# A change to a kernel

A Trainium2 kernel in raw Bass. Each change is traced through the code before it is run; then its result is given, and at the end why.

## The inputs

The reference program's inputs, by name, type and shape:

~~~text
x: float32 [12500, 160]
src: int32 [212500]
dst: int32 [212500]
edge_attr_3: float32 [212500, 3]
edge_attr_4: float32 [212500, 4]
edge_attr_64: float32 [212500, 64]
node_vec1: float32 [12500, 1]
L0_gnn_ln1_w0: float32 [64]
L0_gnn_ln1_b0: float32 [64]
L0_gnn_ln1_w1: float32 [32]
L0_gnn_ln2_w0: float32 [64]
L0_gnn_ln2_b0: float32 [64]
L0_gnn_ln2_w1: float32 [32]
L0_gnn_msrc_ws: float32 [64, 64]
L0_gnn_msrc_wv: float32 [32, 32]
L0_gnn_mdst_ws: float32 [64, 64]
L0_gnn_mdst_bs: float32 [64]
L0_gnn_mdst_wv: float32 [32, 32]
L0_gnn_rw1: float32 [64, 64]
L0_gnn_rb1: float32 [64]
L0_gnn_rg1: float32 [64]
L0_gnn_rbe1: float32 [64]
L0_gnn_rw2: float32 [64, 64]
L0_gnn_rb2: float32 [64]
L0_gnn_rg2: float32 [64]
L0_gnn_rbe2: float32 [64]
L0_gnn_rw3: float32 [64, 224]
L0_gnn_roff: float32 [224]
L0_gnn_lin_ws: float32 [96, 128]
L0_gnn_lin_bs: float32 [128]
L0_gnn_lin_wv: float32 [128, 32]
L0_gnn_alpha_dot: float32 [8, 8]
L0_gnn_proj_ws: float32 [64, 64]
L0_gnn_proj_bs: float32 [64]
L0_gnn_proj_wv: float32 [32, 32]
L0_gnn_f1_ws: float32 [64, 192]
L0_gnn_f1_bs: float32 [192]
L0_gnn_f1_wv: float32 [32, 64]
L0_gnn_f2_ws: float32 [128, 64]
L0_gnn_f2_bs: float32 [64]
L0_gnn_f2_wv: float32 [64, 32]
L1_gnn_lin1_ws: float32 [64, 64]
L1_gnn_lin1_wv: float32 [32, 32]
L1_gnn_fc_w1: float32 [64, 64]
L1_gnn_fc_w2: float32 [64, 224]
L1_gnn_sc_ws: float32 [64, 96]
L1_gnn_sc_wv: float32 [32, 32]
L1_gnn_lin2_ws: float32 [96, 96]
L1_gnn_lin2_wv: float32 [128, 32]
~~~

## The kernel

This version passes the check below. Parts that the changes do not touch are left out, as marked.

~~~python
from contextlib import ExitStack
import numpy as np
import concourse.bass as bass
from concourse import mybir
F32 = mybir.dt.float32
I32 = mybir.dt.int32
BF16 = mybir.dt.bfloat16
ALU = mybir.AluOpType
ACT = mybir.ActivationFunctionType
AX = mybir.AxisListType
P = 128
Q = 32
NODES, EDGES = 12500, 212500
S, V, D = 64, 32, 3
VD = V * D
# ... lines 16 to 18 left out
TILES = -(-EDGES // P)
BLOCKS = -(-NODES // P)
UNIT = 4
ITER = 2 * UNIT
ITERS = -(-(TILES + BLOCKS - 1) // ITER)
STEPS = ITERS * ITER
STEP_COLS = -(-(STEPS + 2 * ITER) // P)
TABLE = STEP_COLS * P
NB = 7
NODE_ITERS = BLOCKS // NB
assert NODE_ITERS * NB == BLOCKS
EPS = 1e-5
# ... lines 31 to 36 stand in the diff
PAIR_TABLE = PAIR_COLS * P
TABLES = "natural_log_exp_and_others"
SILU_TABLES = "silu_and_others"
KEYED = HEADS + 1
MSG = FEAT + HEADS
CHAN = 2 * S + VD + V + VD
CONV_ROW = S + 4 * V
REC = 6
AGG_A, AGG_B = S + VD + V + P, 2 * P
AGG = AGG_A + AGG_B
# ... lines 47 to 53 left out
class Arena:
# ... lines 55 to 58 left out
    def sb(self, name, shape, dt=F32):
        return self.ctx.enter_context(self.nc.sbuf_tensor(f"{self.tag}_{name}", shape, dt))
    def banks(self):
        return self.ctx.enter_context(self.nc.psum_tensor(f"{self.tag}_banks", [P, 8, 512], F32))
    def sem(self, name):
        self.sems.append(self.nc.alloc_semaphore(f"{self.tag}_{name}"))
        return self.sems[-1]
# ... lines 66 to 68 left out
class Chain:
    def __init__(self, engine, sem, turn=0, per=0):
        self.engine, self.sem, self.base, self.n, self.per = engine, sem, turn * per, 0, per
    def link(self, ins):
        self.n += 1
        ins.then_inc(self.sem, 1)
        self.engine.wait_ge(self.sem, self.base + self.n)
    def close(self):
        assert self.n == self.per, (self.n, self.per)
def hold(engine, passed, *waits):
    for s, value in waits:
        engine.wait_ge(s, value)
    engine.sem_inc(passed, 1)
def load_kron(eng, done, dst, row, col, w):
    k, m = w.shape
    for d in range(D):
        eng.dma_start(dst[row + d:row + D * k:D, col + d:col + D * m:D], w,
                      allow_slow_non_contiguous=True).then_inc(done, 16)
    return D * 16
def load_planes(eng, done, dst, col, w, planes):
    k, m = w.shape
    for n, d in enumerate(planes):
        eng.dma_start(dst[d:D * k:D, col + n * m:col + n * m + m], w).then_inc(done, 16)
    return len(planes) * 16
def row_of(v):
    return v.rearrange("(a n) -> a n", a=1)
def col_of(v):
# ... lines 96 to 102 stand in the diff
        bi = a.sb("bi", [P, 2, tiles], I32)
        bf = a.sb("bf", [P, 2, tiles])
        count = a.sb("count", [P, tiles])
        upto = a.sb("upto", [P, tiles])
        start = a.sb("start", [P, tiles])
        shift = a.sb("shift", [P, tiles])
        dshift = a.sb("dshift", [P, tiles])
        ones = a.sb("ones", [P, tiles])
# ... lines 111 to 118 stand in the diff
        with nc.Block() as block:
            @block.sync
            def _(sp):
                sp.dma_start(di[:, 0, :], spread(dst_first)).then_inc(loaded, 16)
                sp.dma_start(di[:, 1, :], spread(dst_last)).then_inc(loaded, 16)
                sp.wait_ge(table_done, 1)
                for n, where in enumerate((step_tile, step_block)):
                    sp.dma_start(where.rearrange("(c p) -> p c", p=P), ti[:, n, :],
                                 allow_slow_non_contiguous=True).then_inc(stored, 16)
                sp.dma_start(step_base.rearrange("(c p) -> p c", p=P), tf[:, 2, :],
                             allow_slow_non_contiguous=True).then_inc(stored, 16)
                sp.wait_ge(stored, 48)
            @block.gpsimd
            def _(pool):
                nc.gpsimd.iota(si[:, :], pattern=[[P, cols]], base=0, channel_multiplier=1).then_inc(numbered, 1)
            @block.vector
            def _(dve):
                v = nc.vector
                c = Chain(dve, counted)
                v.memset(ones[:, :], 1.0)
# ... lines 139 to 145 stand in the diff
                c.link(v.scalar_tensor_tensor(count[:, :], bf[:, 1, :], 1.0, bf[:, 0, :], ALU.add, ALU.subtract))
                c.link(v.tensor_tensor_scan(upto[:, :], ones[:, :], count[:, :], 0.0, ALU.mult, ALU.add))
                c.link(v.tensor_tensor(start[:, :], upto[:, :], count[:, :], ALU.subtract))
                c.link(v.tensor_tensor(shift[:, :], bf[:, 0, :], start[:, :], ALU.subtract))
                v.tensor_copy(dshift[:, 0:1], shift[:, 0:1])
# ... lines 151 to 164 stand in the diff
    c.link(v.tensor_scalar(mu[:, :], mu[:, :], -1.0 / S, None, ALU.mult))
    c.link(v.tensor_tensor(cs[:, :, 0:S], x[:, :, 0:S], bc(mu[:, :], 2, S), ALU.add))
    v.tensor_tensor(sq[:, :, 0:S], cs[:, :, 0:S], cs[:, :, 0:S], ALU.mult)
    c.link(v.tensor_tensor(sq[:, :, S:FEAT], x[:, :, S:FEAT], x[:, :, S:FEAT], ALU.mult))
    v.tensor_reduce(stat[:, 0, :], sq[:, :, 0:S], AX.X, ALU.add)
# ... lines 170 to 187 left out
        cols = slice(b % 4 * P, b % 4 * P + P)
# ... lines 189 to 191 left out
def turned(banks, rows, first):
    for n, cols in enumerate((4 * P, (NB - 4) * P)):
        yield banks[0:rows, first + n, 0:cols], slice(n * 4 * P, n * 4 * P + cols)
# ... lines 195 to 199 left out
def phase_nodes_in(nc, x, w, src_table, dst_feat):
    with ExitStack() as ctx:
# ... lines 202 to 219 left out
        (cleared, ident_ready, zeroed, weights, x_ready, summed, rooted, normed, turned_pe, turned_sb, mapped,
         dst_kept, src_kept, stored, dve_chain, act_chain, sp_passed) = (a.sem(n) for n in (
             "cleared", "ident_ready", "zeroed", "weights", "x_ready", "summed", "rooted", "normed", "turned_pe",
             "turned_sb", "mapped", "dst_kept", "src_kept", "stored", "dve_chain", "act_chain", "sp_passed"))
        xr = x.rearrange("(i j p) f -> i p j f", j=NB, p=P)
        tr = src_table.rearrange("(i j p) f -> i p j f", j=NB, p=P)
        with nc.Block() as block:
# ... lines 227 to 231 left out
            def _(sp):
# ... lines 233 to 244 left out
                with sp.Fori(0, NODE_ITERS) as i:
                    sp.dma_start(xb[:, :, :], xr[i]).then_inc(x_ready, 16)
                    hold(sp, sp_passed, (src_kept, i + 1))
                    sp.dma_start(tr[i], out[:, :, :]).then_inc(stored, 16)
                    hold(sp, sp_passed, (stored, 16 * i + 16))
            @block.vector
            def _(dve):
                v = nc.vector
                v.memset(dst_feat[:, BLOCKS, :], 0.0)
                with dve.Fori(0, NODE_ITERS) as i:
# ... lines 255 to 261 left out
                    for b in range(NB):
                        p = banks[:, (4 + b) % 8, :]
                        v.tensor_tensor(dst_feat[:, bass.ds(i * NB + b, 1), 0:S].rearrange("p a f -> p (a f)"),
                                        p[:, S:2 * S], bias[:, :], ALU.add)
                        last = v.tensor_copy(dst_feat[:, bass.ds(i * NB + b, 1), S:FEAT].rearrange("p a f -> p (a f)"),
# ... lines 267 to 303 left out
def phase_edges(nc, attention, x_table, esT, src_dst, geometry, step_tile, step_block, step_base, w,
# ... lines 305 to 313 left out
    with ExitStack() as ctx:
# ... lines 315 to 330 left out
        tiles_sb = a.sb("tiles_sb", [1, TABLE], I32)
        blocks_sb = a.sb("blocks_sb", [1, TABLE], I32)
# ... lines 333 to 335 left out
        idx = [a.sb(f"idx{h}", [P, UNIT, 2], I32) for h in range(2)]
# ... lines 337 to 357 left out
        names = ("cleared ident_ready zeroed weights prepared tables prep_chain es_landed x_done v_done sq_done "
                 "log_done rs_done xn_done z_done e_done u_done r_done h_done df_done rel_done oh_done "
                 "ohT_done oht_done val_done key_done gsq_done glen_done glog_done gr_done yx_done m_done madd_done w_done "
                 "wev_done p_done dot_done cross_done prod_done bt_done bev_done lin_done act_post ty_done "
                 "ea_done u2_done r2_done sl_done ad_done post_done agg_done acc_done first_ready sp_passed pool_passed").split()
        sem = {n: a.sem(n) for n in names}
        (cleared, ident_ready, zeroed, weights, prepared, tables, prep_chain, es_landed, x_done, v_done, sq_done,
         log_done, rs_done, xn_done, z_done, e_done, u_done, r_done, h_done, df_done, rel_done, oh_done,
         ohT_done, oht_done, val_done, key_done, gsq_done, glen_done, glog_done, gr_done, yx_done, m_done, madd_done, w_done,
         wev_done, p_done, dot_done, cross_done, prod_done, bt_done, bev_done, lin_done, act_post, ty_done,
         ea_done, u2_done, r2_done, sl_done, ad_done, post_done, agg_done, acc_done, first_ready, sp_passed, pool_passed) = (sem[n] for n in names)
        idx_landed = [a.sem(f"idx_landed{h}") for h in range(2)]
        geo_landed = [a.sem(f"geo_landed{h}") for h in range(2)]
        src_landed = [a.sem(f"src_landed{h}") for h in range(2)]
        msg_stored = [a.sem(f"msg_stored{h}") for h in range(2)]
        key_stored = [a.sem(f"key_stored{h}") for h in range(2)]
# ... lines 374 to 377 left out
        with nc.Block() as block:
            @block.sync
            def _(sp):
                def load(dst, source, slow=False):
                    sp.dma_start(dst, source, allow_slow_non_contiguous=slow).then_inc(weights, 16)
                    n_weights[0] += 16
                sp.dma_start(tiles_sb[:, :], row_of(step_tile)).then_inc(tables, 16)
                sp.dma_start(blocks_sb[:, :], row_of(step_block)).then_inc(tables, 16)
                sp.dma_start(base[:, :], spread(step_base)).then_inc(tables, 16)
                if attention:
                    for h in range(2):
                        sp.dma_start(dummy[:, 0:1], row_of(step_base)[:, 0:1]).then_inc(msg_stored[h], 16)
                        sp.wait_ge(msg_stored[h], 16)
                        sp.dma_start(dummy[:, 0:1], row_of(step_base)[:, 0:1]).then_inc(key_stored[h], 16)
# ... lines 392 to 394 left out
                for h in range(2):
                    r = slice(h * S, h * S + S)
                    load(w_last[r, :], w["w_last"])
                    for n in range(layers):
                        load(net[n][r, r], w["net"][n])
                    if attention:
                        for n in range(2):
                            for col, name in enumerate(("rb", "rg", "rbe")):
                                load(net_cols[r, n, col:col + 1], col_of(w[name][n]))
                if attention:
                    for n in range(2):
                        load(rb_rows[:, n, :], spread(w["rb"][n]))
                load(w_a[0:S, V:V + ls], w["lin_ws"][0:S, :])
                load(w_a[S:2 * S, 0:V], w["lin_wv"][0:S, :])
                load(w_b[VD:P, 0:ls], w["lin_ws"][S:S + V, :])
# ... lines 410 to 418 left out
                sp.sem_inc(first_ready, 1)
                def tile_of(step):
                    return sp.value_load(tiles_sb[0:1, bass.ds(step, 1)], min_val=0, max_val=TILES - 1)
                def load_es(j):
                    for u in range(ITER):
                        t = tile_of(ITER * j + u)
                        sp.dma_start(es[u // UNIT * S:u // UNIT * S + S, u % UNIT * P:u % UNIT * P + P],
                                     esT[bass.ds(t, 1), :, :].rearrange("a r p -> (a r) p")).then_inc(es_landed, 16)
# ... lines 427 to 438 left out
                def store(k, h):
                    hold(sp, sp_passed, (post_done, k + 1))
                    sp.dma_start(messages[:, bass.ds(UNIT * k, UNIT), :], msg[h][:, :, :]).then_inc(msg_stored[h], 16)
                    sp.dma_start(keyed[:, bass.ds(UNIT * k, UNIT), :], key[h][:, :, :]).then_inc(key_stored[h], 16)
# ... lines 443 to 448 left out
                with sp.Fori(0, ITERS) as i:
                    for h in range(2):
# ... lines 451 to 453 left out
                        load_half(k, h, wait_idx, lambda: hold(sp, sp_passed, (prod_done, k - 1)))
# ... lines 455 to 496 left out
            def _(pe):
# ... lines 498 to 508 left out
                def turn_onehot(k, h):
                    pe.wait_ge(oh_done, k + 1)
# ... lines 511 to 563 left out
                def aggregate(k, h):
                    pe.wait_ge(post_done, k + 1)
                    pe.wait_ge(acc_done, UNIT * k + 1)
# ... lines 567 to 605 left out
            def _(act):
# ... lines 607 to 645 left out
                def channels_out(k):
                    for c, rows in enumerate((P, P, VD)):
                        act.wait_ge(bt_done, 3 * k + c + 1)
                        s.activation(chT[0:rows, c, :], banks[0:rows, BT + c % 2, :], ACT.Copy).then_inc(bev_done, 1)
# ... lines 650 to 698 left out
            def _(dve):
# ... lines 700 to 729 left out
                else:
# ... lines 731 to 740 left out
                    v.memset(sums[:, :, :], 0.0).then_inc(acc_done, 1)
                v.memset(rowsum[:, :, :], 0.0).then_inc(prepared, 1)
                def one_hots(k, h, i):
# ... lines 744 to 746 left out
                    v.tensor_tensor(rel[:, :], dstf[:, :], base[:, bass.ds(UNIT * k, UNIT)], ALU.subtract).then_inc(rel_done, 1)
                    dve.wait_ge(rel_done, k + 1)
                    for u in range(UNIT):
                        last = v.tensor_scalar(onehot[h][:, u * P:u * P + P], number[:, :], rel[:, u:u + 1], None, ALU.is_equal)
                    last.then_inc(oh_done, 1)
                    if attention:
                        v.tensor_scalar(valid[:, 0, :], rel[:, :], 0.0, None, ALU.is_ge).then_inc(val_done, 1)
                        dve.wait_ge(val_done, 2 * k + 1)
                        v.scalar_tensor_tensor(valid[:, 1, :], rel[:, :], float(P - 1), valid[:, 0, :],
                                               ALU.is_le, ALU.mult).then_inc(val_done, 1)
# ... lines 757 to 796 left out
                def products(k, h):
# ... lines 798 to 802 left out
                    v.tensor_tensor(p0[:, :, :, :], mv, bc(y[:, :, 0:3], 2, V), ALU.mult).then_inc(p_done, 1)
                    v.tensor_tensor(p1[:, :, :, :], mv, bc(y[:, :, 1:4], 2, V), ALU.mult)
                    v.tensor_tensor(p2[:, :, :, :], mv, bc(y[:, :, 2:5], 2, V), ALU.mult).then_inc(p_done, 1)
                    dve.wait_ge(p_done, 2 * k + 2)
                    v.tensor_reduce(dot[:, :, :], p0[:, :, :, :], AX.X, ALU.add).then_inc(dot_done, 1)
                    dve.wait_ge(dot_done, k + 1)
# ... lines 809 to 860 left out
                def accumulate(k):
                    bs = [dve.value_load(blocks_sb[0:1, bass.ds(UNIT * k + u, 1)], min_val=0, max_val=BLOCKS)
                          for u in range(UNIT)]
                    for u in range(UNIT):
                        if u % 2 == 0:
                            dve.wait_ge(agg_done, 2 * k + u // 2 + 1)
                        at = sums[:, bass.ds(bs[u], 1), :].rearrange("p a f -> p (a f)")
                        dve.wait_ge(acc_done, UNIT * k + u + 1)
                        v.tensor_tensor(at, at, banks[:, (BM, BV)[u // 2], u % 2 * mcols:u % 2 * mcols + mcols],
                                        ALU.add).then_inc(acc_done, 1)
# ... lines 871 to 913 left out
def phase_softmax(nc, keyed):
    L = STEPS
    with ExitStack() as ctx:
# ... lines 917 to 928 left out
        (cleared, ident_ready, edge_set, loaded, chain, ends_ready, ends_turned, carried, enter_turned, shifted,
         exped, stored) = (a.sem(n) for n in (
             "cleared", "ident_ready", "edge_set", "loaded", "chain", "ends_ready", "ends_turned", "carried",
             "enter_turned", "shifted", "exped", "stored"))
        rows = keyed.rearrange("(q l) f -> q l f", l=L)
        with nc.Block() as block:
# ... lines 935 to 939 left out
            def _(sp):
                sp.dma_start(kd[:, :, :], rows).then_inc(loaded, 16)
# ... lines 942 to 947 left out
                sp.dma_start(rows, kd[:, :, :]).then_inc(stored, 16)
                sp.wait_ge(stored, 16)
# ... lines 950 to 1000 left out
def phase_attend(nc, messages, keyed, step_block, step_base, sums):
    BANK = 3
    with ExitStack() as ctx:
# ... lines 1004 to 1007 left out
        blocks_sb = a.sb("blocks_sb", [1, TABLE], I32)
# ... lines 1009 to 1013 left out
        (tables, numbered, rel_done, oh_done, wm_done, agg_done, acc_done, sp_passed) = (a.sem(n) for n in (
            "tables", "numbered", "rel_done", "oh_done", "wm_done", "agg_done", "acc_done", "sp_passed"))
        landed = [a.sem(f"landed{h}") for h in range(2)]
        view = keyed.rearrange("(s p) f -> p s f", p=P)
        with nc.Block() as block:
            @block.sync
            def _(sp):
                sp.dma_start(blocks_sb[:, :], row_of(step_block)).then_inc(tables, 16)
                sp.dma_start(base[:, :], spread(step_base)).then_inc(tables, 16)
                def load(j, h):
                    sp.dma_start(msg[h][:, :, :], messages[:, bass.ds(ITER * j, ITER), :]).then_inc(landed[h], 16)
                    sp.dma_start(kd[h][:, :, :], view[:, bass.ds(ITER * j, ITER), :]).then_inc(landed[h], 16)
# ... lines 1026 to 1054 left out
            def _(pe):
                t = nc.tensor
                def aggregate(j, h):
                    pe.wait_ge(oh_done, j + 1)
                    pe.wait_ge(wm_done, j + 1)
                    if not isinstance(j, int):
                        pe.wait_ge(acc_done, ITER * (j - 1))
# ... lines 1062 to 1071 left out
            def _(dve):
                v = nc.vector
                def one_hots(j, h, i):
# ... lines 1075 to 1077 left out
                    v.scalar_tensor_tensor(rel[h][:, :], kd[h][:, :, HEADS], -1.0, base[:, bass.ds(ITER * j, ITER)],
                                           ALU.add, ALU.subtract).then_inc(rel_done, 1)
                    dve.wait_ge(rel_done, j + 1)
                    for u in range(ITER):
                        last = v.tensor_scalar(onehot[h][:, u, :], number[:, :], rel[h][:, u:u + 1], None, ALU.is_equal)
                    last.then_inc(oh_done, 1)
                def accumulate(j, h):
                    dve.wait_ge(agg_done, j + 1)
                    for u in range(ITER):
                        b = dve.value_load(blocks_sb[0:1, bass.ds(ITER * j + u, 1)], min_val=0, max_val=BLOCKS)
                        at = sums[:, bass.ds(b, 1), :].rearrange("p a f -> p (a f)")
                        dve.wait_ge(acc_done, ITER * j + u + 1)
                        v.tensor_tensor(at, at, banks[:, 3 * h + u // BANK, u % BANK * MSG:u % BANK * MSG + MSG],
                                        ALU.add).then_inc(acc_done, 1)
                dve.wait_ge(tables, 32)
                dve.wait_ge(numbered, 1)
                v.memset(sums[:, :, :], 0.0).then_inc(acc_done, 1)
                one_hots(0, 0, 0)
                with dve.Fori(0, ITERS // 2 - 1) as i:
                    one_hots(2 * i + 1, 1, i)
                    accumulate(2 * i, 0)
                    one_hots(2 * i + 2, 0, i + 1)
                    accumulate(2 * i + 1, 1)
                one_hots(ITERS - 1, 1, ITERS // 2 - 1)
                accumulate(ITERS - 2, 0)
                accumulate(ITERS - 1, 1)
def phase_nodes_mid(nc, x, attr, w, w1, sums, x_mid, src_table):
# ... lines 1105 to 1107 left out
    with ExitStack() as ctx:
# ... lines 1109 to 1116 left out
        attr_sb = a.sb("attr_sb", [P, BLOCKS])
# ... lines 1118 to 1124 left out
        names = ("cleared ident_ready zeroed weights x_ready chain achain ns_done turned1 out1 projected summed rooted "
                 "normed turned2 out2 mapped ffs_done exped gated turned3 out3 mapped2 summed2 rooted2 xl_done turned4 "
                 "out4 mapped3 h_done stored sp_passed").split()
        sem = {n: a.sem(n) for n in names}
        xr, xo, tr = (q.rearrange("(i j p) f -> i p j f", j=NB, p=P) for q in (x, x_mid, src_table))
        q = lambda n: sem[n]
        wait = lambda e, n, i: e.wait_ge(sem[n], i + 1)
# ... lines 1132 to 1136 left out
        with nc.Block() as block:
# ... lines 1138 to 1144 left out
            def _(sp):
# ... lines 1146 to 1165 left out
                with sp.Fori(0, NODE_ITERS) as i:
                    sp.dma_start(xb[:, :, :], xr[i]).then_inc(q("x_ready"), 16)
                    hold(sp, q("sp_passed"), (q("xl_done"), i + 1))
                    sp.dma_start(xo[i], out[:, :, :]).then_inc(q("stored"), 16)
                    hold(sp, q("sp_passed"), (q("h_done"), i + 1))
                    sp.dma_start(tr[i], ho[:, :, :]).then_inc(q("stored"), 16)
                    hold(sp, q("sp_passed"), (q("stored"), 32 * (i + 1)))
            @block.vector
            def _(dve):
                v = nc.vector
                dve.wait_ge(q("weights"), 16 * W)
                v.tensor_scalar(l1_s[:, :], l1_s[:, :], float(S) ** -0.5, None, ALU.mult)
                v.tensor_scalar(l1_v[:, :], l1_v[:, :], float(V) ** -0.5, None, ALU.mult)
                with dve.Fori(0, NODE_ITERS) as i:
                    c = Chain(dve, q("chain"), i, 22)
                    dve.wait_ge(q("x_ready"), 16 * (i + 1))
                    su = sums[:, bass.ds(i * NB, NB), :]
                    c.link(v.tensor_scalar(den[:, :, :], su[:, :, FEAT:MSG], 1e-12, None, ALU.add))
                    c.link(v.reciprocal(den[:, :, :], den[:, :, :]))
                    v.tensor_copy(at[:, :], attr_sb[:, bass.ds(i * NB, NB)])
# ... lines 1186 to 1233 left out
            def _(act):
# ... lines 1235 to 1244 left out
                with act.Fori(0, NODE_ITERS) as i:
# ... lines 1246 to 1258 left out
                    for first, dst, rows in ((0, sT, P), (2, vT, VD), (4, v2T, VD)):
                        for p, cols in turned(banks, rows, first):
                            last = s.activation(dst[0:rows, cols], p, ACT.Copy)
# ... lines 1262 to 1308 left out
def phase_conv(nc, x_table, esT, record, step_tile, step_block, step_base, w1, agg):
    T = 2 * PAIR_ITER
# ... lines 1311 to 1313 left out
    with ExitStack() as ctx:
# ... lines 1315 to 1318 left out
        tiles_sb, blocks_sb = a.sb("tiles_sb", [1, PAIR_TABLE], I32), a.sb("blocks_sb", [1, PAIR_TABLE], I32)
        base, keep = a.sb("base", [P, PAIR_TABLE]), a.sb("keep", [P, PAIR_TABLE])
        es = [a.sb(f"es{h}", [P, PAIR_ITER * P]) for h in range(2)]
        hid = [a.sb(f"hid{h}", [P, PAIR_ITER * P]) for h in range(2)]
        rec = [a.sb(f"rec{h}", [P, T, REC], I32) for h in range(2)]
        src = [a.sb(f"src{h}", [P, T, 2, CONV_ROW]) for h in range(2)]
        dstf, rel, keep4 = a.sb("dstf", [P, T]), a.sb("rel", [P, T]), [a.sb(f"keep4{h}", [P, PAIR_ITER]) for h in range(2)]
        onehot = [a.sb(f"onehot{h}", [P, T, P]) for h in range(2)]
# ... lines 1327 to 1339 stand in the diff
        geo = [r[:, :, 2:REC].bitcast(F32) for r in rec]
        pairs = esT.rearrange("(s u) r p -> s (u r) p", u=2)
        rows = agg.rearrange("(b p) f -> b p f", p=P)
        W = 2 * (1 + 4)
        with nc.Block() as block:
            @block.sync
            def _(sp):
# ... lines 1347 to 1353 stand in the diff
                    r = slice(h * S, h * S + S)
                    sp.dma_start(net[r, r], w1["fc_w1"]).then_inc(weights, 16)
                    sp.dma_start(w_last[r, 0:S], fc2[:, S:2 * S]).then_inc(weights, 16)
                    sp.dma_start(w_last[r, S:2 * S], fc2[:, 0:S]).then_inc(weights, 16)
# ... lines 1358 to 1365 stand in the diff
                            .then_inc(rec_landed[h], 16)
                        sp.dma_start(es[h][:, n * P:n * P + P],
                                     pairs[bass.ds(t, 1), :, :].rearrange("a r p -> (a r) p")).then_inc(es_landed[h], 16)
                load(0, 0)
                load(1, 1)
                with sp.Fori(0, PAIR_ITERS // 2) as i:
                    for h in range(2):
# ... lines 1373 to 1389 stand in the diff
                g.iota(number[:, :], pattern=[[1, P]], base=0, channel_multiplier=0,
                       allow_small_or_imprecise_dtypes=True).then_inc(numbered, 1)
                g.memset(net[:, :], 0.0).then_inc(zeroed, 1)
                def gather(h, turn):
                    hold(pool, pool_passed, (rec_landed[h], 16 * PAIR_ITER * (turn + 1)))
                    for u in range(T):
                        g.indirect_dma_start(out=src[h][:, u, 0, :], out_offset=None, in_=x_table[:, :],
                                             in_offset=bass.IndirectOffsetOnAxis(ap=rec[h][:, u, 0:1], axis=0))\
                            .then_inc(src_landed[h], 16)
                gather(0, 0)
                with pool.Fori(0, PAIR_ITERS // 2) as i:
                    for h in range(2):
                        it = 2 * i + h
                        pool.wait_ge(prod_done, PAIR_ITER * it + 1)
                        gather(1 - h, i + h)
                pool.wait_ge(src_landed[0], 16 * T * (PAIR_ITERS // 2 + 1))
                pool.wait_ge(src_landed[1], 16 * T * (PAIR_ITERS // 2))
            @block.tensor
            def _(pe):
                t = nc.tensor
                def net_map(it, h, turn):
                    pe.wait_ge(es_landed[h], 16 * PAIR_ITER * (turn + 1))
# ... lines 1412 to 1421 left out
                def aggregate(g, h, n, it):
                    first, second = BA + 2 * (n % 2), BA + 2 * (n % 2) + 1
                    pe.wait_ge(prod_done, g + 2)
                    pe.wait_ge(oh_done, it + 1)
                    pe.wait_ge(soh_done, it + 1)
                    pe.wait_ge(acc_done, 2 * g + 2)
# ... lines 1428 to 1441 left out
                pe.sem_inc(agg_done, 2)
# ... lines 1443 to 1445 left out
                with pe.Fori(0, PAIR_ITERS // 2) as i:
                    for h in range(2):
                        it = 2 * i + h
                        net_map(it + 1, 1 - h, i + h)
                        for n in range(PAIR_ITER):
                            g = PAIR_ITER * it + n
                            if n < PAIR_ITER - 1:
# ... lines 1453 to 1457 left out
            def _(act):
# ... lines 1459 to 1463 left out
                def scale_onehots(it, h):
                    act.wait_ge(oh_done, it + 1)
                    if not isinstance(it, int):
                        act.wait_ge(agg_done, 2 + 2 * PAIR_ITER * (it - 1))
# ... lines 1468 to 1471 left out
                    last.then_inc(soh_done, 1)
                def scale_sources(it, h, turn):
# ... lines 1474 to 1477 left out
                    last.then_inc(src0_done, 1)
# ... lines 1479 to 1481 left out
                with act.Fori(0, PAIR_ITERS // 2) as i:
# ... lines 1483 to 1488 left out
            def _(dve):
                v = nc.vector
                def one_hots(it, h, turn):
                    dve.wait_ge(rec_landed[h], 16 * PAIR_ITER * (turn + 1))
                    if not isinstance(it, int):
                        dve.wait_ge(agg_done, 2 + 2 * PAIR_ITER * (it - 1))
                        dve.wait_ge(soh_done, it)
                        dve.wait_ge(acc_done, 4 + 2 * PAIR_ITER * (it - 1))
                    v.tensor_copy(keep4[h][:, :], keep[:, bass.ds(PAIR_ITER * it, PAIR_ITER)])
                    v.tensor_copy(dstf[:, :], rec[h][:, :, 1]).then_inc(dst_done, 1)
                    dve.wait_ge(dst_done, it + 1)
                    v.tensor_tensor(rel[:, :].rearrange("p (s u) -> p s u", u=2), dstf[:, :].rearrange("p (s u) -> p s u", u=2),
                                    bc(base[:, bass.ds(PAIR_ITER * it, PAIR_ITER)], 2, 2), ALU.subtract).then_inc(rel_done, 1)
                    dve.wait_ge(rel_done, it + 1)
                    v.tensor_tensor(onehot[h][:, :, :], bc(number[:, :], 1, T), bc(rel[:, :], 2, P), ALU.is_equal)\
                        .then_inc(oh_done, 1)
                def dots(it, h, turn):
                    dve.wait_ge(src_landed[h], 16 * T * (turn + 1))
                    v.tensor_tensor(p0[:, :, :, :], src[h][:, :, 0, S:FEAT].rearrange("p u (d c) -> p u d c", d=D),
                                    bc(geo[h][:, :, 1:1 + D], 3, V), ALU.mult).then_inc(p_done, 1)
                    dve.wait_ge(p_done, it + 1)
                    v.tensor_tensor(dot[h][:, :, :], p0[:, :, 0, :], p0[:, :, 1, :], ALU.add).then_inc(half_done, 1)
                    dve.wait_ge(half_done, it + 1)
                    v.tensor_tensor(dot[h][:, :, :], dot[h][:, :, :], p0[:, :, 2, :], ALU.add).then_inc(dot_done, 1)
                def products(g, h, n, it):
# ... lines 1514 to 1516 left out
                    dve.wait_ge(src0_done, it + 1)
                    dve.wait_ge(dot_done, it + 1)
# ... lines 1519 to 1524 left out
                                    x[:, :, 1, S:FEAT].rearrange("p u (d c) -> p u d c", d=D), ALU.mult)
                    w5 = bc(w[:, :, 2 * S + 2 * V:WN], 2, 2)
                    for k in range(2):
                        v.tensor_tensor(out[:, :, 4 * V * k:4 * V * k + 2 * V].rearrange("p u (d c) -> p u d c", d=2), w5,
                                        x[:, :, 0, S + 2 * V * k:S + 2 * V * k + 2 * V].rearrange("p u (d c) -> p u d c", d=2),
# ... lines 1530 to 1539 stand in the diff
                                               ALU.mult, ALU.add).then_inc(acc_done, 1)
                dve.sem_inc(prod_done, 1)
# ... lines 1542 to 1549 stand in the diff
                v.tensor_scalar(w_last[:, 0:2 * S + V], w_last[:, 0:2 * S + V], f, None, ALU.mult)
                v.tensor_scalar(w_last[:, 2 * S + V:2 * S + 2 * V], w_last[:, 2 * S + V:2 * S + 2 * V], f * 3.0 ** -0.5, None, ALU.mult)
                v.tensor_scalar(w_last[:, 2 * S + 2 * V:WN], w_last[:, 2 * S + 2 * V:WN], f * 2.0 ** -0.5, None, ALU.mult)\
                    .then_inc(scaled_w, 1)
                dve.wait_ge(prep, 1)
                dve.wait_ge(numbered, 1)
# ... lines 1556 to 1558 left out
                with dve.Fori(0, PAIR_ITERS // 2) as i:
                    for h in range(2):
                        it = 2 * i + h
                        for n in range(PAIR_ITER):
                            g = PAIR_ITER * it + n
                            if n < PAIR_ITER - 1:
                                products(g + 1, h, n + 1, it)
                            else:
# ... lines 1567 to 1573 stand in the diff
    M = S + V + VD
    CHUNKS = ((0, S + 2 * V), (S + 2 * V, AGG_A - P), (AGG_A - P, AGG_A), (AGG_A, AGG_A + P), (AGG_A + P, AGG))
    PARTS = len(CHUNKS) + 2
    with ExitStack() as ctx:
        a = Arena(nc, ctx, "out")
        banks = a.banks()
# ... lines 1580 to 1582 left out
        attr_sb = a.sb("attr_sb", [P, BLOCKS])
        xb = [a.sb(f"xb{h}", [P, NB, FEAT]) for h in range(2)]
        ag = [a.sb(f"ag{h}", [P, NB, AGG]) for h in range(2)]
# ... lines 1586 to 1591 left out
        names = ("cleared ident_ready zeroed weights scaled chain achain turned_pe turned_sb mapped pre_done exped "
                 "summed rooted y_done sp_passed pe_passed").split()
        sem = {n: a.sem(n) for n in names}
        q = lambda n: sem[n]
        wait = lambda e, n, i: e.wait_ge(sem[n], i + 1)
        loaded = [a.sem(f"loaded{h}") for h in range(2)]
        stored = [a.sem(f"stored{h}") for h in range(2)]
        xr, yr, ar = (r.rearrange("(i j p) f -> i p j f", j=NB, p=P) for r in (x_mid, y, agg[0:BLOCKS * P, :]))
        W = 16 * (2 + D + 3 + 2 + 3 * D)
        with nc.Block() as block:
# ... lines 1602 to 1608 left out
            def _(sp):
                done = q("weights")
                def comp(k, rows, w, c):
                    sp.dma_start(big[k][rows[0]:rows[1], S + V + c:M:D], w, allow_slow_non_contiguous=True).then_inc(done, 16)
                def load(i, h):
                    sp.dma_start(xb[h][:, :, :], xr[i]).then_inc(loaded[h], 16)
                    sp.dma_start(ag[h][:, :, :], ar[i]).then_inc(loaded[h], 16)
                load(0, 0)
                load(1, 1)
# ... lines 1618 to 1637 left out
                for h in range(2):
                    sp.sem_inc(stored[h], 16)
                sp.wait_ge(done, W)
                def store(i, h):
                    hold(sp, q("sp_passed"), (q("y_done"), i + 1))
                    sp.dma_start(yr[i], yb[h][:, :, :]).then_inc(stored[h], 16)
                with sp.Fori(0, NODE_ITERS // 2 - 1) as i:
                    for h in range(2):
                        store(2 * i + h, h)
                        load(2 * i + 2 + h, h)
                for h in range(2):
                    store(NODE_ITERS - 2 + h, h)
                for h in range(2):
                    sp.wait_ge(stored[h], 16 * (NODE_ITERS // 2 + 1))
            @block.tensor
            def _(pe):
                t = nc.tensor
                def turn(i, h, turn_no):
                    pe.wait_ge(loaded[h], 32 * (turn_no + 1))
                    for c, (source, lo, hi) in enumerate([(ag[h], lo, hi) for lo, hi in CHUNKS] +
# ... lines 1658 to 1661 left out
                        hold(pe, q("pe_passed"), (q("turned_sb"), free + 3))
# ... lines 1663 to 1666 left out
                def maps(i):
                    pe.wait_ge(q("turned_sb"), PARTS * (i + 1) + 2)
                    pe.wait_ge(q("pre_done"), i + 1)
                    for b in range(NB):
                        out = banks[:, 4 + b // 2, b % 2 * M:b % 2 * M + M]
                        cols = slice(b * P, b * P + P)
                        def part(k, rows, w, lo, hi, start=False, stop=False):
                            return t.matmul(out[:, lo:hi], turnedT[0:rows, k, cols], w[:, :][:, lo:hi] if w in big else w[:, :],
# ... lines 1675 to 1682 left out
                pe.sem_inc(q("turned_sb"), 2)
# ... lines 1684 to 1695 left out
            def _(act):
                s = nc.scalar
                s.preload_act_table_set(TABLES)
                rows = [hi - lo for lo, hi in CHUNKS] + [S, VD]
                def turned_out(i, parts):
                    for c in parts:
                        act.wait_ge(q("turned_pe"), PARTS * i + c + 1)
                        for p, cols in turned(banks, rows[c], c % 2 * 2):
                            last = s.activation(turnedT[0:rows[c], c, cols], p, ACT.Copy)
# ... lines 1705 to 1722 left out
            def _(dve):
                v = nc.vector
                dve.wait_ge(q("weights"), W)
                f_s, f_v = 0.25 * float(S + V) ** -0.5, 0.25 * float(4 * V) ** -0.5
# ... lines 1727 to 1731 left out
                v.tensor_scalar(sc_s[:, :], sc_s[:, :], float(S) ** -0.5, None, ALU.mult)
                v.tensor_scalar(sc_v[:, :], sc_v[:, :], float(V) ** -0.5, None, ALU.mult).then_inc(q("scaled"), 1)
                dve.sem_inc(q("pre_done"), 1)
                def finish(i, h, turn_no):
                    c = Chain(dve, q("chain"), i, 10)
                    c.link(v.tensor_copy(at[:, :], attr_sb[:, bass.ds(i * NB, NB)]))
# ... lines 1738 to 1754 left out
                    dve.wait_ge(stored[h], 16 * (turn_no + 1))
# ... lines 1756 to 1764 left out
def build(nc, t, y):
    w = {n: t["L0_gnn_" + n] for n in L0}
    w1 = {n: t["L1_gnn_" + n] for n in L1}
    def scratch(name, shape, dt=F32):
        return nc.dram_tensor(name, shape, dt, kind="Internal").ap()
    step_tile, step_block = scratch("step_tile", (TABLE,), I32), scratch("step_block", (TABLE,), I32)
    step_base = scratch("step_base", (TABLE,))
    pair_tile, pair_block = scratch("pair_tile", (PAIR_TABLE,), I32), scratch("pair_block", (PAIR_TABLE,), I32)
# ... lines 1773 to 1783 stand in the diff
                    dict(net=[w["rw1"], w["rw2"]], w_last=w["rw3"], rb=[w["rb1"], w["rb2"]], rg=[w["rg1"], w["rg2"]],
                         rbe=[w["rbe1"], w["rbe2"]], roff=w["roff"], lin_ws=w["lin_ws"], lin_bs=w["lin_bs"],
                         lin_wv=w["lin_wv"], adot=w["alpha_dot"]),
                    dst_feat=dst_feat, messages=messages, keyed=keyed.rearrange("(s p) f -> p s f", p=P))
    phase_softmax(nc, keyed)
    with nc.sbuf_tensor("att_sums", [P, BLOCKS + 1, MSG], F32) as sums:
        phase_attend(nc, messages, keyed, step_block, step_base, sums)
        phase_nodes_mid(nc, t["x"], t["attr"], w, w1, sums, x_mid, conv_table)
    phase_conv(nc, conv_table, t["esT"], t["conv_rec"], pair_tile, pair_block, pair_base, w1, agg)
    phase_nodes_out(nc, x_mid, t["attr"], w1, agg, y)
def kernel(**inputs):
    import concourse.bacc as bacc
    from concourse.bass_utils import run_bass_kernel_spmd
    def padded(a, rows, fill=0):
        a = np.ascontiguousarray(a)
        out = np.full((rows,) + a.shape[1:], fill, a.dtype)
        out[:a.shape[0]] = a
        return out
    E, N, E2 = TILES * P, BLOCKS * P, 2 * PAIRS * P
# ... lines 1803 to 1805 left out
    record = np.concatenate([src2[:, None], dst2[:, None], attr4], axis=1).reshape(PAIRS, 2, P, REC)
    arrays = {
        "x": padded(inputs["x"], N),
        "attr": np.ascontiguousarray(padded(inputs["node_vec1"], N).reshape(BLOCKS, P).T),
        "src_dst": np.ascontiguousarray(np.stack([src, dst], axis=1)).reshape(TILES, P, 2),
        "dst_first": np.ascontiguousarray(dst[0::P]),
        "dst_last": np.ascontiguousarray(dst[P - 1::P]),
        "pair_first": np.ascontiguousarray(dst2[0::2 * P]),
        "pair_last": np.ascontiguousarray(dst2[2 * P - 1::2 * P]),
        "conv_rec": np.ascontiguousarray(record.transpose(0, 2, 1, 3)),
        "esT": np.ascontiguousarray(padded(inputs["edge_attr_64"], E2).reshape(2 * PAIRS, P, S).transpose(0, 2, 1)),
        "edge_vec": padded(inputs["edge_attr_3"], E).reshape(TILES, P, D),
# ... lines 1818 to 1827 left out
~~~

## The check

Each version is built for the chip and then run in the instruction-level simulator with its race detector on. The run must end, and the outputs must be finite and agree with the reference within bounds. A version can fail by a data race, a semaphore race, a deadlock, NaN or inf, wrong values, a read of memory that it has not written, or a refusal by the build. The simulator fills memory that was never written with NaN and refuses most reads of bytes that still belong to an earlier tile.

## Change 1, to the kernel above

~~~diff
--- before.py
+++ after.py
@@ -31,6 +31,7 @@
 BIG = 1e30
 PAIRS = -(-TILES // 2)
 PAIR_ITER = 4
+RING = 4
 PAIR_ITERS = 2 * (-(-(PAIRS + BLOCKS - 1) // (2 * PAIR_ITER)))
 PAIR_STEPS = PAIR_ITERS * PAIR_ITER
 PAIR_COLS = -(-(PAIR_STEPS + 2 * PAIR_ITER) // P)
@@ -96,7 +97,7 @@
     return v.rearrange("(n a) -> n a", a=1)
 def spread(v, n=P):
     return row_of(v).broadcast_to([n, v.shape[0]])
-def phase_steps(nc, tag, tiles, cols, cover, dst_first, dst_last, step_tile, step_block, step_base):
+def phase_steps(nc, tag, tiles, cols, spare, dst_first, dst_last, step_tile, step_block, step_base):
     with ExitStack() as ctx:
         a = Arena(nc, ctx, tag)
         di = a.sb("di", [P, 2, tiles], I32)
@@ -111,8 +112,9 @@
         junk = a.sb("junk", [P, 2, tiles])
         si = a.sb("si", [P, cols], I32)
         sf = a.sb("sf", [P, cols])
-        acc = a.sb("acc", [P, 2, cols])
-        tf = a.sb("tf", [P, 3, cols])
+        acc = a.sb("acc", [P, 3, cols])
+        tf = a.sb("tf", [P, 4, cols])
+        sf1, si4 = a.sb("sf1", [P, cols]), a.sb("si4", [P, cols], I32)
         ti = a.sb("ti", [P, 2, cols], I32)
         loaded, numbered, counted, table_done, stored = (
             a.sem(n) for n in ("loaded", "numbered", "counted", "table_done", "stored"))
@@ -139,7 +141,7 @@
                 dve.wait_ge(loaded, 32)
                 c.link(v.tensor_scalar(bi[:, :, :], di[:, :, :], 7, None, ALU.arith_shift_right))
                 c.link(v.tensor_copy(bf[:, :, :], bi[:, :, :]))
-                if cover:
+                if spare:
                     v.memset(bf[:, 1, tiles - 1:tiles], float(BLOCKS - 1))
                     c.link(v.memset(bf[:, 0, 0:1], 0.0))
                     c.link(v.scalar_tensor_tensor(bf[:, 0, 1:], bf[:, 1, :tiles - 1], 1.0, bf[:, 0, 1:], ALU.add, ALU.min))
@@ -151,14 +153,30 @@
                 c.link(v.tensor_tensor(dshift[:, 1:], shift[:, 1:], shift[:, :tiles - 1], ALU.subtract))
                 dve.wait_ge(numbered, 1)
                 c.link(v.tensor_copy(sf[:, :], si[:, :]))
+                if spare:
+                    c.link(v.tensor_scalar(sf1[:, :], sf[:, :], 1.0, None, ALU.add))
+                    c.link(v.tensor_scalar(si4[:, :], si[:, :], spare - 1, None, ALU.bitwise_and))
                 for col in range(cols):
                     for n, what in enumerate((ones, dshift)):
                         c.link(v.scalar_tensor_tensor(junk[:, n, :], start[:, :], sf[:, col:col + 1], what[:, :],
                                                       ALU.is_le, ALU.mult, accum_out=acc[:, n, col:col + 1]))
+                    if spare:
+                        c.link(v.scalar_tensor_tensor(junk[:, 0, :], start[:, :], sf1[:, col:col + 1], dshift[:, :],
+                                                      ALU.is_le, ALU.mult, accum_out=acc[:, 2, col:col + 1]))
                 c.link(v.tensor_scalar(tf[:, 0, :], acc[:, 0, :], -1.0, None, ALU.add))
                 c.link(v.tensor_tensor(tf[:, 1, :], acc[:, 1, :], sf[:, :], ALU.add))
                 c.link(v.tensor_scalar(tf[:, 1, :], tf[:, 1, :], float(BLOCKS), None, ALU.min))
                 c.link(v.tensor_scalar(tf[:, 2, :], tf[:, 1, :], float(P), None, ALU.mult))
+                if spare:
+                    c.link(v.tensor_tensor(acc[:, 2, :], acc[:, 2, :], sf1[:, :], ALU.add))
+                    c.link(v.tensor_scalar(acc[:, 2, :], acc[:, 2, :], float(BLOCKS), None, ALU.min))
+                    c.link(v.tensor_tensor(acc[:, 2, :], acc[:, 2, :], tf[:, 1, :], ALU.subtract))
+                    c.link(v.tensor_scalar(acc[:, 2, :], acc[:, 2, :], 0.0, None, ALU.is_equal))
+                    c.link(v.tensor_copy(tf[:, 3, :], si4[:, :]))
+                    c.link(v.tensor_scalar(tf[:, 3, :], tf[:, 3, :], float(BLOCKS), None, ALU.add))
+                    c.link(v.tensor_tensor(tf[:, 3, :], tf[:, 3, :], tf[:, 1, :], ALU.subtract))
+                    c.link(v.tensor_tensor(tf[:, 3, :], tf[:, 3, :], acc[:, 2, :], ALU.mult))
+                    c.link(v.tensor_tensor(tf[:, 1, :], tf[:, 1, :], tf[:, 3, :], ALU.add))
                 v.tensor_copy(ti[:, :, :], tf[:, 0:2, :]).then_inc(table_done, 1)
 def eq_norm_sums(v, c, x, mu, cs, sq, stat):
     c.link(v.tensor_reduce(mu[:, :], x[:, :, 0:S], AX.X, ALU.add))
@@ -1327,13 +1345,14 @@
         scaled = [a.sb(f"scaled{h}", [P, T, D, P]) for h in range(2)]
         p0, dot = a.sb("p0", [P, T, D, V]), [a.sb(f"dot{h}", [P, T, V]) for h in range(2)]
         prod = [a.sb(f"prod{h}", [P, 2, O_S2 + V]) for h in range(2)]
-        acc = [a.sb(f"acc{h}", [P, AGG]) for h in range(2)]
+        acc = [a.sb(f"acc{r}", [P, AGG]) for r in range(RING)]
         (zeroed, numbered, tables, weights, scaled_w, prep, x_done, hid_done, w_done, prod_done, agg_done, acc_done,
-         oh_done, soh_done, src0_done, dot_done, dst_done, rel_done, p_done, half_done, stored, sp_passed, pool_passed) = (
+         oh_done, soh_done, src0_done, dot_done, dst_done, rel_done, p_done, half_done, sp_passed, pool_passed) = (
             a.sem(n) for n in ("zeroed", "numbered", "tables", "weights", "scaled_w", "prep", "x_done", "hid_done",
                                "w_done", "prod_done", "agg_done", "acc_done", "oh_done", "soh_done", "src0_done",
-                               "dot_done", "dst_done", "rel_done", "p_done", "half_done", "stored", "sp_passed",
+                               "dot_done", "dst_done", "rel_done", "p_done", "half_done", "sp_passed",
                                "pool_passed"))
+        stored = [a.sem(f"stored{r}") for r in range(RING)]
         es_landed = [a.sem(f"es_landed{h}") for h in range(2)]
         rec_landed = [a.sem(f"rec_landed{h}") for h in range(2)]
         src_landed = [a.sem(f"src_landed{h}") for h in range(2)]
@@ -1347,7 +1366,8 @@
                 sp.dma_start(tiles_sb[:, :], row_of(step_tile)).then_inc(tables, 16)
                 sp.dma_start(blocks_sb[:, :], row_of(step_block)).then_inc(tables, 16)
                 sp.dma_start(base[:, :], spread(step_base)).then_inc(tables, 16)
-                sp.sem_inc(stored, 32)
+                for q in stored:
+                    sp.sem_inc(q, 16)
                 sp.wait_ge(zeroed, 1)
                 fc2 = w1["fc_w2"]
                 for h in range(2):
@@ -1358,8 +1378,8 @@
                     sp.dma_start(w_last[r, 2 * S:2 * S + V], fc2[:, 2 * S:2 * S + V]).then_inc(weights, 16)
                     sp.dma_start(w_last[r, 2 * S + V:WN], fc2[:, 2 * S + V:WN]).then_inc(weights, 16)
                 sp.wait_ge(tables, 48)
-                def load(it, h):
-                    for n in range(PAIR_ITER):
+                def load(it, h, parts=range(PAIR_ITER)):
+                    for n in parts:
                         t = sp.value_load(tiles_sb[0:1, bass.ds(PAIR_ITER * it + n, 1)], min_val=0, max_val=PAIRS - 1)
                         sp.dma_start(rec[h][:, 2 * n:2 * n + 2, :],
                                      record[bass.ds(t, 1), :, :, :].rearrange("a p u c -> (a p) u c"))\
@@ -1373,17 +1393,19 @@
                         it = 2 * i + h
                         hold(sp, sp_passed, (x_done, it + 1), (soh_done, it + 1), (src0_done, it + 1), (dot_done, it + 1),
                              (src_landed[h], 16 * T * (i + 1)))
-                        load(it + 2, h)
                         for n in range(PAIR_ITER):
+                            load(it + 2, h, (n,))
                             g = PAIR_ITER * it + n
-                            b = sp.value_load(blocks_sb[0:1, bass.ds(g, 1)], min_val=0, max_val=BLOCKS)
-                            hold(sp, sp_passed, (acc_done, 4 + 2 * (g + 1)), (stored, 32 + 16 * g))
-                            sp.dma_start(rows[bass.ds(b, 1), :, :].rearrange("a p f -> (a p) f"), acc[n % 2][:, :])\
-                                .then_inc(stored, 16)
+                            b = sp.value_load(blocks_sb[0:1, bass.ds(g, 1)], min_val=0, max_val=BLOCKS + RING - 1)
+                            hold(sp, sp_passed, (stored[n], 16 * (it + 1)))
+                            hold(sp, sp_passed, (acc_done, 4 + 2 * (g + 1)))
+                            sp.dma_start(rows[bass.ds(b, 1), :, :].rearrange("a p f -> (a p) f"), acc[n][:, :])\
+                                .then_inc(stored[n], 16)
                 for h in range(2):
                     sp.wait_ge(es_landed[h], 16 * PAIR_ITER * (PAIR_ITERS // 2 + 1))
                     sp.wait_ge(rec_landed[h], 16 * PAIR_ITER * (PAIR_ITERS // 2 + 1))
-                sp.wait_ge(stored, 32 + 16 * PAIR_STEPS)
+                for q in stored:
+                    sp.wait_ge(q, 16 * (PAIR_ITERS + 1))
             @block.gpsimd
             def _(pool):
                 g = nc.gpsimd
@@ -1530,10 +1552,10 @@
                                         ALU.mult)
                     v.tensor_tensor(out[:, :, O_S2:O_S2 + V], w[:, :, 2 * S + V:2 * S + 2 * V], dot[h][:, us, :], ALU.mult)\
                         .then_inc(prod_done, 1)
-                def accumulate(g, h, n):
-                    dve.wait_ge(stored, 16 + 16 * g)
+                def accumulate(g, h, n, it):
+                    dve.wait_ge(stored[n], 16 * (it + 1))
                     dve.wait_ge(acc_done, 4 + 2 * g)
-                    old, new, k = acc[1 - n % 2], acc[n % 2], keep4[h][:, n:n + 1]
+                    old, new, k = acc[(n - 1) % RING], acc[n], keep4[h][:, n:n + 1]
                     for part, (lo, hi) in enumerate(((0, AGG_A), (AGG_A, AGG))):
                         dve.wait_ge(agg_done, 2 + 2 * g + part + 1)
                         v.scalar_tensor_tensor(new[:, lo:hi], old[:, lo:hi], k, banks[:, BA + 2 * (n % 2) + part, 0:hi - lo],
@@ -1542,8 +1564,7 @@
                 dve.wait_ge(tables, 48)
                 v.tensor_tensor(keep[:, 1:], base[:, 1:], base[:, 0:PAIR_TABLE - 1], ALU.is_equal)
                 v.memset(keep[:, 0:1], 0.0).then_inc(prep, 1)
-                for q in acc:
-                    v.memset(q[:, :], 0.0).then_inc(acc_done, 2)
+                v.memset(acc[RING - 1][:, :], 0.0).then_inc(acc_done, 4)
                 dve.wait_ge(weights, 16 * W)
                 f = float(S) ** -0.5
                 v.tensor_scalar(net[:, :], net[:, :], f, None, ALU.mult)
@@ -1567,7 +1588,7 @@
                                 products(g + 1, 1 - h, 0, it + 1)
                             if n == 0:
                                 one_hots(it + 1, 1 - h, i + h)
-                            accumulate(g, h, n)
+                            accumulate(g, h, n, it)
                             if n == 2:
                                 dots(it + 1, 1 - h, i + h)
 def phase_nodes_out(nc, x_mid, attr, w1, agg, y):
@@ -1773,11 +1794,11 @@
     pair_base = scratch("pair_base", (PAIR_TABLE,))
     src_table, x_mid = (scratch(n, (BLOCKS * P, FEAT)) for n in ("src_table", "x_mid"))
     conv_table = scratch("conv_table", (BLOCKS * P, CONV_ROW))
-    agg = scratch("agg", ((BLOCKS + 1) * P, AGG))
+    agg = scratch("agg", ((BLOCKS + RING) * P, AGG))
     messages = scratch("messages", (P, STEPS, FEAT))
     keyed = scratch("keyed", (STEPS * P, KEYED))
-    phase_steps(nc, "steps", TILES, STEP_COLS, False, t["dst_first"], t["dst_last"], step_tile, step_block, step_base)
-    phase_steps(nc, "pairs", PAIRS, PAIR_COLS, True, t["pair_first"], t["pair_last"], pair_tile, pair_block, pair_base)
+    phase_steps(nc, "steps", TILES, STEP_COLS, 0, t["dst_first"], t["dst_last"], step_tile, step_block, step_base)
+    phase_steps(nc, "pairs", PAIRS, PAIR_COLS, RING, t["pair_first"], t["pair_last"], pair_tile, pair_block, pair_base)
     with nc.sbuf_tensor("dst_feat", [P, BLOCKS + 1, FEAT], F32) as dst_feat:
         phase_nodes_in(nc, t["x"], w, src_table, dst_feat)
         phase_edges(nc, True, src_table, t["esT"], t["src_dst"], t["edge_vec"], step_tile, step_block, step_base,
~~~

### Trace

1. The diff, hunk by hunk.
   - `RING = 4` is new.
   - `phase_steps` takes `spare` for `cover`. Its `acc` grows to 3 planes and its `tf` to 4, and `sf1` and `si4` are new.
   - For the pairs table, new Vector ops compute the next step's block and rewrite `tf[:, 1, :]`.
   - In `phase_conv`, `acc` goes from 2 to 4 buffers and `stored` becomes four semaphores, each seeded with 16.
   - `load` takes `parts`, and its parts are interleaved with the stores of `rows`. The hold is split in two, the bound on `b` rises to BLOCKS + 3, and the final waits are per slot.
   - `accumulate` gains `it`, waits on `stored[n]`, and reads `acc[(n - 1) % RING]`.
   - A single memset of `acc[3]` adds 4 to `acc_done`.
   - `agg` grows to (BLOCKS + 4)·P rows, and the two `phase_steps` calls pass 0 and RING.

2. Constants. TILES = 1661, PAIRS = 831 and BLOCKS = 98. PAIRS + BLOCKS − 1 = 928 = 8·116, so PAIR_ITERS = 232 and PAIR_STEPS = 928. PAIR_COLS = ceil(936/128) = 8 and PAIR_TABLE = 1024. The highest table index read by a load is 4·(231+2)+3 = 935, which is in range.

3. Are the new table ops ordered on the Vector engine? Every one is wrapped in `c.link`, which increments and then waits for that count. `sf1` and `si4` are written whole before the column loop. The loop writes `acc[:, 2, col:col+1]` for all 8 columns before `acc[:, 2, :]` is read. The reuse of `junk[:, 0, :]` follows a link. The closing `tensor_copy` to `ti` follows the link on `tf[:, 1, :]`. No adjacent pair is left without a wait.

4. Legality. `bitwise_and` with immediate 3 runs int32 to int32, the same form as `arith_shift_right` on `bi`. The Trainium skill's page on DVE scalar operands and raw-bit mode says AND and shifts are exact there, with the immediate as a raw pattern. Block and step numbers are under 2^24, so the fp32 arithmetic is exact. `si` is complete, since `numbered` was waited on earlier.

5. Does the table give each real row exactly one writer? For step s, `tf[1]` = min(s + sum of dshift over start ≤ s, 98). The new plane is min(s+1 + sum of dshift over start ≤ s+1, 98), which is the block of step s+1. Where they are equal, `tf[3]` = 98 + (s&3) − block is added, giving 98 + (s&3). Where they differ, zero is added and the real block stays.
   - With the cover adjustment, a tile's first block is min(previous last + 1, own first). For sorted destinations it is never below the previous last, so blocks do not decrease.
   - Example: blocks 5, 5, 5, 6 at steps 40 to 43 go to rows 98, 99, 5, and then 6 if step 44 differs.
   - `spare` also forces block 0 at the front and 97 at the end, and gaps are covered. Each block therefore appears and its last step writes its row.

6. Does the last real step keep its row if it is 927, the last executed? The count of steps is at most 97 + 831 = 928. For step 927, s+1 = 928 gives 98 by the formula, without needing an executed step. 97 differs from 98, so row 97 is written. Tail steps have 98 now and 98 next, so they go to 98 + (s&3).

7. Does redirection damage `base` or `keep`? `tf[:, 2, :]` is computed as `tf[:, 1, :]` times P before the rewrite, and it is linked. `keep` comes from `base`, so one-hots and carrying are unaffected. The printed reader of the conv `blocks_sb` is the store. The step table gets `spare` 0, so `step_block` in the other phases is unchanged.

8. DRAM write against write. Formerly `(stored, 32 + 16 * g)` serialised all stores; now four can be in flight. The DMA page of the Trainium skill says two DMAs on one queue are not ordered in completion, so queue order cannot be counted on. Can two in flight hit one row?
   - Real rows are written once each, by step 5.
   - Spare row 98 + (g&3) equals 98 + n because g = 4·it + n. Only slot n writes it.
   - The store at (it, n) follows `hold(sp, sp_passed, (stored[n], 16 * (it + 1)))`. At it = 0 the seed is 16. At it = 1 the wait is 32, so the first store is complete. At it = 231 it is 3712 = 16 + 16·231.
   
   The suspected overlap closes on that hold together with `si4`.

9. Semaphore counting. Each `stored[n]` has at most one DMA in flight, because the next is issued only once the full count has arrived. That satisfies the skill's rule against two in-flight DMAs sharing a semaphore. The final wait 16·233 = 16 + 16·232 matches. The seed comes from SP before its own stores.

10. The SBUF ring. `accumulate(g, h, n, it)` writes `acc[n]` after `dve.wait_ge(stored[n], 16 * (it + 1))`, so the store of g−4 has ended. The reader of the old `acc[n]` was accumulate g−3, which completed by `dve.wait_ge(acc_done, 4 + 2 * g)`. SP reads `acc[n]` after `acc_done` ≥ 4 + 2(g+1), which means both parts are done. Reading `acc[n]` as `old` during its store is read against read.

11. First trip. g = 0 reads `acc[3]`, memset to zero, under the wait for 4. `acc[0]` is written over both parts, 0 to 576, and likewise 1 and 2 before they are read. g = 3 overwrites `acc[3]` after `acc_done` ≥ 10, past its read by g = 0. No NaN source arises.

12. `acc_done` still starts at 4. PE waits for `2 * g + 2`: 2 at g = 0, 4 at g = 1, and 6 at g = 2, which is accumulate 0 finished on the same bank pair. Moving from 0 to 4 in one increment satisfies the same waits.

13. Can interleaving the loads deadlock? Part 3 of load(it+2) is issued after store 4it+2, which needs accumulate 4it+2. DVE performs that in trip it, and the calls before it there use data of it and it+1. `one_hots(it+2)` runs only in trip it+1. The load of it+1 needs accumulate 4it−2, reached in trip it−1, before PE `net_map(it+1)` and the gather for it+1 are called in trip it. On PE, `net_map(it+1)` stands at the top of trip it. The PE lines placing `aggregate` are left out; accumulate 4it−2 needs aggregate 4it−2, and the DVE schedule requires it in trip it−1. No cycle is found in the printed order.

14. Overwrites by the loads. All four parts still follow the hold on `x_done`, `soh_done`, `src0_done`, `dot_done` and `src_landed[h]`, so `rec[h]` and `es[h]` are no more exposed than before. Counts per buffer remain 4·(116+1).

15. `sp_passed` gains one increment per store, and no printed wait reads it. The previous `stored` ran to 32 + 16·928 = 14880, far higher than any new count.

16. Space and bounds. `acc` adds 2·576·4 = 4608 bytes per partition. The printed conv buffers come to roughly 100 KB, far from the limit. `rows` has 102 blocks, and the largest `b` is 101. `phase_nodes_out` reads `agg[0:BLOCKS * P, :]`, so the spares are excluded.

17. Callers. The one printed call of `accumulate` passes `it`. Prologue `load(0, 0)` and `load(1, 1)` take the default `parts`. Lines 1556 to 1558 are left out, and nothing printed suggests they call `accumulate`, since the loop covers g = 0 to 927.

18. Weighing. No fault was found. The riskiest new access is the set of up to four concurrent stores into `agg`. It is closed by the redirect of all but a block's last step to row 98 + (s&3), with the `stored[n]` hold serialising that row. The remaining doubt lies in the left-out PE and ACT order against the later loads. The version is expected to pass.

Verdict before the run: it passes the check (chance of passing: 88 in 100).

### Result

The version passed the check.

## Why change 1 passed

A near version failed with a semaphore race:

~~~text
SemaphoreRace: DVE (I-5628) waits for semaphore $120 conv_stored >= 128, which can be met by SP (I-4580) (incremented it to 128) and also by SP (I-4752) (incremented it to 176): on hardware the wait may pass after either.
~~~

From that version to this one (the hunks that bear on the fault; one other is left out):

~~~diff
--- before.py
+++ after.py
@@ -1347,9 +1348,10 @@
         acc = [a.sb(f"acc{r}", [P, AGG]) for r in range(RING)]
         (zeroed, numbered, tables, weights, scaled_w, prep, x_done, hid_done, w_done, prod_done, agg_done, acc_done,
-         oh_done, soh_done, src0_done, dot_done, dst_done, rel_done, p_done, half_done, stored, sp_passed, pool_passed) = (
+         oh_done, soh_done, src0_done, dot_done, dst_done, rel_done, p_done, half_done, sp_passed, pool_passed) = (
             a.sem(n) for n in ("zeroed", "numbered", "tables", "weights", "scaled_w", "prep", "x_done", "hid_done",
                                "w_done", "prod_done", "agg_done", "acc_done", "oh_done", "soh_done", "src0_done",
-                               "dot_done", "dst_done", "rel_done", "p_done", "half_done", "stored", "sp_passed",
+                               "dot_done", "dst_done", "rel_done", "p_done", "half_done", "sp_passed",
                                "pool_passed"))
+        stored = [a.sem(f"stored{r}") for r in range(RING)]
         es_landed = [a.sem(f"es_landed{h}") for h in range(2)]
         rec_landed = [a.sem(f"rec_landed{h}") for h in range(2)]
@@ -1365,5 +1367,6 @@
                 sp.dma_start(blocks_sb[:, :], row_of(step_block)).then_inc(tables, 16)
                 sp.dma_start(base[:, :], spread(step_base)).then_inc(tables, 16)
-                sp.sem_inc(stored, 16 * RING)
+                for q in stored:
+                    sp.sem_inc(q, 16)
                 sp.wait_ge(zeroed, 1)
                 fc2 = w1["fc_w2"]
@@ -1395,11 +1398,13 @@
                             g = PAIR_ITER * it + n
                             b = sp.value_load(blocks_sb[0:1, bass.ds(g, 1)], min_val=0, max_val=BLOCKS + RING - 1)
-                            hold(sp, sp_passed, (acc_done, 4 + 2 * (g + 1)), (stored, 16 * (g + 1)))
+                            hold(sp, sp_passed, (stored[n], 16 * (it + 1)))
+                            hold(sp, sp_passed, (acc_done, 4 + 2 * (g + 1)))
                             sp.dma_start(rows[bass.ds(b, 1), :, :].rearrange("a p f -> (a p) f"), acc[n][:, :])\
-                                .then_inc(stored, 16)
+                                .then_inc(stored[n], 16)
                 for h in range(2):
                     sp.wait_ge(es_landed[h], 16 * PAIR_ITER * (PAIR_ITERS // 2 + 1))
                     sp.wait_ge(rec_landed[h], 16 * PAIR_ITER * (PAIR_ITERS // 2 + 1))
-                sp.wait_ge(stored, 16 * (RING + PAIR_STEPS))
+                for q in stored:
+                    sp.wait_ge(q, 16 * (PAIR_ITERS + 1))
             @block.gpsimd
             def _(pool):
@@ -1548,6 +1553,6 @@
                     v.tensor_tensor(out[:, :, O_S2:O_S2 + V], w[:, :, 2 * S + V:2 * S + 2 * V], dot[h][:, us, :], ALU.mult)\
                         .then_inc(prod_done, 1)
-                def accumulate(g, h, n):
-                    dve.wait_ge(stored, 16 * (g + 1))
+                def accumulate(g, h, n, it):
+                    dve.wait_ge(stored[n], 16 * (it + 1))
                     dve.wait_ge(acc_done, 4 + 2 * g)
                     old, new, k = acc[(n - 1) % RING], acc[n], keep4[h][:, n:n + 1]
@@ -1584,5 +1589,5 @@
                             if n == 0:
                                 one_hots(it + 1, 1 - h, i + h)
-                            accumulate(g, h, n)
+                            accumulate(g, h, n, it)
                             if n == 2:
                                 dots(it + 1, 1 - h, i + h)
~~~

The change lets up to four stores into `agg` be in flight, and the Trainium skill's DMA page says DMAs on one queue are not ordered in completion. The riskiest point is therefore how a freed slot is recognised. The near version used one `stored` seeded with 16·4 = 64, and Vector waited `dve.wait_ge(stored, 16 * (g + 1))`. The message's value 128 is the wait of g = 7, meant to prove that store 3 has left `acc[3]`. Stores 0 to 6 can be issued by then and bring the count to 64 + 16·7 = 176. The two SP instructions are likely stores 3 and 6. Stores 4 to 6 can fill the count while store 3 still reads.

Here `dve.wait_ge(stored[n], 16 * (it + 1))` counts one slot, and SP's hold on `stored[n]` admits the next store only after the previous one is complete. The deciding rule is the message's, and the DMA page agrees: one semaphore per in-flight slot.

Destinations stay apart too. A block's last step alone writes its real row, and other steps go to 98 + (s & 3), one row per slot. The added `ALU.min` caps the next block at 98, so tail steps compare equal and are redirected. Without it they would share row 98. That failure was not run in isolation.

The trace in hindsight. The forecast was right. Steps 8 and 9 decided it: one DMA in flight per `stored[n]`, with the full count awaited before reuse. Step 10 closed the ring on the same wait. Step 6 relied correctly on the capped next block. Recounted: 232 iterations, 928 steps, 3712 at `it` = 231, a final wait of 3728, `acc_done` 10 at g = 3, and 4608 added bytes. Step 13 rested partly on left-out PE lines and step 17 on left-out prologue lines. The pass settles both doubts in the simulator, though not on a chip.

To carry over. When a store ring deepens so that several DMAs are in flight, check that each slot has its own completion semaphore and that simultaneous destinations differ, including in the padded tail steps.
